# A change to a kernel

A Trainium2 kernel in Tile for eight cores. Each change is traced through the code before it is run; then its result is given, and at the end why.

## The inputs

From the reference program:

~~~python
kernel_name = 'mk_adj_preln_d1_adj_r2_330335'
_drawn_inputs = setup_float32
def setup_float32(seed: int=0):
    np.random.seed(seed)
    _w = jnp.asarray
    def _rec_inputs():
        import jax
        import jax.numpy as jnp
        _gk = jax.random.key(0)
        x = -0.003407 + 1.001 * jax.random.normal(jax.random.fold_in(_gk, 1), (64, 128, 128), jnp.float32)
        _a = jax.random.bernoulli(jax.random.fold_in(_gk, 2), 0.015625, (64, 128, 128))
        _a = jnp.logical_or(_a, jnp.swapaxes(_a, -1, -2))
        _a = jnp.logical_or(_a, jnp.eye(128, dtype=bool))
        _af = _a.astype(jnp.float32)
        _af = _af * jax.random.uniform(jax.random.fold_in(_gk, 3), (64, 128, 128), jnp.float32, 0.05, 1)
        adj = _af
        return (x, adj)
    x, adj = _rec_inputs()
    def _L0_gnn_setup():
        import jax, jax.numpy as jnp
        import numpy as np
        B, S, H, HID = (1, 512, 128, 128)
        LN_EPS = 1e-05
        def _layernorm(y, gamma, beta):
            mu = jnp.mean(y, axis=-1, keepdims=True)
            var = jnp.mean(jnp.square(y - mu), axis=-1, keepdims=True)
            return (y - mu) * jax.lax.rsqrt(var + LN_EPS) * gamma + beta
        key = jax.random.key(0)
        ks = jax.random.split(key, 8)
        x = jax.random.normal(ks[0], (B, S, H), dtype=jnp.float32)
        adj = jax.random.uniform(ks[1], (B, S, S), dtype=jnp.float32)
        W1 = jax.random.normal(ks[2], (2 * H, HID), dtype=jnp.float32) / np.sqrt(2 * H)
        b1 = jnp.zeros((HID,), dtype=jnp.float32)
        W2 = jax.random.normal(ks[3], (HID, HID), dtype=jnp.float32) / np.sqrt(HID)
        b2 = jnp.zeros((HID,), dtype=jnp.float32)
        gamma = jnp.ones((HID,), dtype=jnp.float32)
        beta = jnp.zeros((HID,), dtype=jnp.float32)
        return {'x': x, 'adj': adj, 'W1': W1, 'b1': b1, 'W2': W2, 'b2': b2, 'gamma': gamma, 'beta': beta}
    _L0_gnn_all = _L0_gnn_setup()
    _L0_gnn_in = {k: v for k, v in _L0_gnn_all.items() if k in ('W1', 'b1', 'W2', 'b2', 'gamma', 'beta')}
    del _L0_gnn_all
    return {'x': x, 'adj': adj, 'L0_gnn_W1': _L0_gnn_in['W1'], 'L0_gnn_b1': _L0_gnn_in['b1'], 'L0_gnn_W2': _L0_gnn_in['W2'], 'L0_gnn_b2': _L0_gnn_in['b2'], 'L0_gnn_gamma': _L0_gnn_in['gamma'], 'L0_gnn_beta': _L0_gnn_in['beta']}
def setup_float32(seed=0):
    import zlib
    import numpy as np
    out = dict(_drawn_inputs(seed))
    spreads = {'L0_gnn_b1': (0.0, 0.1),
     'L0_gnn_b2': (0.0, 0.1),
     'L0_gnn_gamma': (1.0, 0.2),
     'L0_gnn_beta': (0.0, 0.1)}
    factors = {}
    for name, (base, spread) in spreads.items():
        noise = np.random.default_rng([zlib.crc32(name.encode()), seed]).standard_normal(out[name].shape)
        drawn = base * np.exp(spread * noise) if base else spread * noise
        out[name] = jnp.asarray(drawn.astype(out[name].dtype))
    for name, factor in factors.items():
        out[name] = (out[name] * factor).astype(out[name].dtype)
    return out
def setup_inputs():
    return {k: jnp.asarray(v).astype(jnp.bfloat16) for k, v in setup_float32(0).items()}
~~~

## The kernel

This version passes the check below.

~~~python
from contextlib import ExitStack
from concourse import mybir
from concourse.bass import MemoryType
from concourse.libnrt import PhysicalAddress
from concourse.replica_groups import get_dma_mask_from_physical, logical_to_physical_core_id
BF = mybir.dt.bfloat16
F32 = mybir.dt.float32
I32 = mybir.dt.int32
U16 = mybir.dt.uint16
ALU = mybir.AluOpType
ACT = mybir.ActivationFunctionType
AX = mybir.AxisListType
LN_EPS = 1e-5
def input_shard_spec():
    c = ("core_a", "core_b", "hbm")
    return {"x": (c, None, None), "adj": (c, None, None)}
def kernel(tc, ins, outs):
    nc = tc.nc
    x, adj = ins["x"], ins["adj"]
    W1, b1, W2, b2 = ins["L0_gnn_W1"], ins["L0_gnn_b1"], ins["L0_gnn_W2"], ins["L0_gnn_b2"]
    gamma, beta = ins["L0_gnn_gamma"], ins["L0_gnn_beta"]
    out = outs[0]
    NB, T = 8, 6
    V = 16 - T
    BIG = float(1 << 23)
    NORM = [(0, 2), (2, 4), (4, 8)]
    SEND = [(0, 2), (2, 4), (4, 6), (6, 8)]
    with ExitStack() as es:
        const = es.enter_context(tc.sbuf_pool(name="const", bufs=1))
        work = es.enter_context(tc.sbuf_pool(name="work", bufs=2))
        deep = es.enter_context(tc.sbuf_pool(name="deep", bufs=3))
        keep = es.enter_context(tc.sbuf_pool(name="keep", bufs=8))
        dram = es.enter_context(tc.tile_pool(name="dram", bufs=1, space=MemoryType.DRAM))
        psb = es.enter_context(tc.psum_pool(name="psb", bufs=2))
        ps1 = es.enter_context(tc.psum_pool(name="ps1", bufs=1))
        def ctile(name, shape, dt):
            return const.tile(shape, dt, name=name)
        x_sb = ctile("x_sb", [128, NB, 128], BF)
        a_sb = ctile("a_sb", [128, NB, 128], BF)
        w1_sb = ctile("w1_sb", [128, 2, 128], BF)
        w2_sb = ctile("w2_sb", [128, 128], BF)
        rows = ctile("rows", [128, 3, 128], BF)
        cols = ctile("cols", [128, 2], BF)
        for n, (lo, hi) in enumerate(NORM):
            nc.sync.dma_start(out=x_sb[:, lo:hi, :], in_=x[lo:hi].rearrange("b i h -> i b h"))
            eng = nc.scalar if n < 2 else nc.sync
            eng.dma_start(out=a_sb[:, lo:hi, :], in_=adj[lo:hi].rearrange("b i j -> i b j"))
            if n == 0:
                nc.sync.dma_start(out=w1_sb[:], in_=W1[:, :].rearrange("(c h) k -> h c k", c=2))
        nc.sync.dma_start(out=w2_sb[:], in_=W2[:, :])
        def iota(t, pattern, base, cm):
            nc.gpsimd.iota(t[:], pattern=pattern, base=base, channel_multiplier=cm,
                           allow_small_or_imprecise_dtypes=True)
        jrow = ctile("jrow", [128, 128], F32)
        iota(jrow, [[-1, 128]], (1 << 23) + 127, 0)
        ident = ctile("ident", [128, 128], BF)
        nc.gpsimd.memset(ident[:], 0.0)
        nc.gpsimd.affine_select(out=ident[:], in_=ident[:], compare_op=ALU.not_equal, fill=1.0,
                                base=0, pattern=[[-1, 128]], channel_multiplier=1)
        jcol = ctile("jcol", [128, 1], F32)
        iota(jcol, [[0, 1]], 127 * 512, -512)
        nc.gpsimd.dma_start(out=rows[:, 0, :], in_=b2[:].partition_broadcast(128))
        nc.gpsimd.dma_start(out=cols[:, 0:1], in_=b1[:].unsqueeze(1))
        nc.gpsimd.dma_start(out=cols[:, 1:2], in_=b2[:].unsqueeze(1))
        for n, v in enumerate((gamma, beta)):
            nc.gpsimd.dma_start(out=rows[:, 1 + n, :], in_=v[:].partition_broadcast(128))
        ecol = ctile("ecol", [128, 1], F32)
        iota(ecol, [[0, 1]], 0, 1)
        vrow = ctile("vrow", [128, V], F32)
        iota(vrow, [[1, V]], 0, 0)
        tri = ctile("tri", [128, 128], BF)
        nc.gpsimd.memset(tri[:], 1.0)
        nc.gpsimd.affine_select(out=tri[:], in_=tri[:], compare_op=ALU.is_ge, fill=0.0,
                                base=0, pattern=[[1, 128]], channel_multiplier=-1)
        fld = ctile("fld", [128, NB, 2, 17], BF)
        nc.gpsimd.memset(fld[:], 0.0)
        H = ctile("H", [128, NB, 129], BF)
        nc.gpsimd.memset(H[:, :, 0:1], 1.0)
        every = ctile("every", [128, 8, NB, 128], BF)
        eps = ctile("eps", [128, 1], F32)
        nc.vector.memset(eps[:], LN_EPS)
        ones = ctile("ones", [128, 1], BF)
        nc.vector.memset(ones[:], 1.0 / 128)
        hT = ctile("hT", [128, NB, 128], BF)
        hh = ctile("hh", [128, NB, 2, 128], BF)
        key = ctile("key", [128, NB, 128], F32)
        key2 = ctile("key2", [128, NB, 128], F32)
        mx = ctile("mx", [128, NB, 16], F32)
        sh = ctile("sh", [128, NB, 16], I32)
        sh16 = sh[:].bitcast(U16).rearrange("p b (t c) -> p b t c", c=2)
        adjs = sh[:].bitcast(BF).rearrange("p b (t c) -> p b t c", c=2)[:, :, :, 1]
        sa = ctile("sa", [128, NB], F32)
        xp = ctile("xp", [128, NB, 128], F32)
        def jr(b, t):
            return fld[:, b, 0, t:t + 1]
        def fields(sl, ss):
            nc.vector.tensor_scalar(sh[:, sl, ss], mx[:, sl, ss].bitcast(I32), 9, None,
                                    op0=ALU.logical_shift_left)
            nc.vector.tensor_copy(fld[:, sl, 0, ss], sh16[:, sl, ss, 0])
        stats = {}
        def norm_a(g):
            lo, hi = NORM[g]
            n_b = hi - lo
            st = work.tile([128, 4, 6], F32, name="st")
            mv = work.tile([128, 4, 2], F32, name="mv")
            rs = work.tile([128, 2, 4], F32, name="rs")
            stats[g] = mv, rs
            for n in range(n_b):
                nc.vector.bn_stats(st[:, n, :], x_sb[:, lo + n, :])
            for n in range(n_b):
                nc.vector.bn_aggr(mv[:, n, :], st[:, n, :])
            nc.scalar.activation(rs[:, 0, 0:n_b], mv[:, 0:n_b, 1], ACT.Sqrt, bias=eps[:])
        def norm_b(g):
            lo, hi = NORM[g]
            n_b = hi - lo
            mv, rs = stats[g]
            nc.vector.reciprocal(rs[:, 0, 0:n_b], rs[:, 0, 0:n_b])
            nc.vector.scalar_tensor_tensor(rs[:, 1, 0:n_b], mv[:, 0:n_b, 0], -1.0, rs[:, 0, 0:n_b],
                                           op0=ALU.mult, op1=ALU.mult)
            xn = work.tile([128, 4, 128], BF, name="xn")
            pT = ps1.tile([128, 4, 128], BF, name="pT", tag="O")
            for n in range(n_b):
                if g < 2:
                    nc.scalar.activation(xn[:, n, :], x_sb[:, lo + n, :], ACT.Identity,
                                         scale=rs[:, 0, n:n + 1], bias=rs[:, 1, n:n + 1])
                else:
                    nc.gpsimd.tensor_scalar(xn[:, n, :], x_sb[:, lo + n, :], rs[:, 0, n:n + 1],
                                            rs[:, 1, n:n + 1], op0=ALU.mult, op1=ALU.add)
                nc.tensor.transpose(pT[:, n, :], xn[:, n, :], ident[:])
            nc.scalar.activation(hT[:, lo:hi, :], pT[:, 0:n_b, :], ACT.Relu)
            pH = ps1.tile([128, 4, 2, 128], F32, name="pH", tag="Y")
            for n in range(n_b):
                nc.tensor.matmul(pH[:, n], lhsT=hT[:, lo + n, :], rhs=w1_sb[:], start=True, stop=True)
            nc.scalar.activation(hh[:, lo:hi], pH[:, 0:n_b], ACT.Copy)
        def top(g):
            lo, hi = NORM[g]
            nc.vector.scalar_tensor_tensor(key[:, lo:hi, :], a_sb[:, lo:hi, :].bitcast(U16), 128.0,
                                           jrow[:].unsqueeze(1).to_broadcast([128, hi - lo, 128]),
                                           op0=ALU.mult, op1=ALU.add)
            for b in range(lo, hi):
                nc.vector.max(mx[:, b, 0:8], key[:, b, :])
            fields(slice(lo, hi), slice(0, 8))
        jB = {}
        def indices(lo, hi):
            n = (hi - lo) * T
            pJ = ps1.tile([128, 128], BF, name="pJ", tag="O")
            jf = work.tile([128, 4 * T], BF, name="jf")
            nc.vector.tensor_copy(jf[:, 0:n].rearrange("p (b t) -> p b t", t=T), fld[:, lo:hi, 0, 0:T])
            nc.tensor.transpose(pJ[0:n, :], jf[:, 0:n], ident[:])
            jT = work.tile([4 * T, 128], BF, name="jT")
            nc.scalar.activation(jT[0:n, :], pJ[0:n, :], ACT.Copy)
            jd = dram.tile([4 * T, 128], BF, name=f"jd{lo}")
            nc.sync.dma_start(out=jd[0:n, :], in_=jT[0:n, :])
            for b in range(lo, hi):
                jB[b] = keep.tile([128, T, 128], BF, name="jB")
                nc.sync.dma_start(out=jB[b][:].rearrange("p t i -> p (t i)"),
                                  in_=jd[(b - lo) * T:(b - lo + 1) * T, :]
                                  .rearrange("t i -> (t i)").partition_broadcast(128))
        w2c = ctile("w2c", [128, 128], BF)
        w2g = ctile("w2g", [128, 129], BF)
        nc.gpsimd.memset(w2g[:, 128:129], 0.0)
        b2g = ctile("b2g", [128, 128], F32)
        b1c = ctile("b1c", [128, 1], F32)
        b2c = ctile("b2c", [128, 1], F32)
        m2 = ctile("m2", [128, 2], F32)
        def weights():
            nc.vector.reduce_sum(m2[:, 0:1], w2_sb[:], axis=AX.X)
            nc.vector.reduce_sum(m2[:, 1:2], rows[:, 0, :], axis=AX.X)
            nc.vector.tensor_scalar(m2[:], m2[:], 1.0 / 128, None, op0=ALU.mult)
            nc.vector.tensor_scalar(w2c[:], w2_sb[:], m2[:, 0:1], None, op0=ALU.subtract)
            nc.gpsimd.tensor_copy(b1c[:], cols[:, 0:1])
            nc.gpsimd.tensor_scalar(b2c[:], cols[:, 1:2], m2[:, 1:2], None, op0=ALU.subtract)
            nc.gpsimd.tensor_tensor(w2g[:, 0:128], w2c[:], rows[:, 1, :], op=ALU.mult)
            nc.gpsimd.tensor_scalar(b2g[:], rows[:, 0, :], m2[:, 1:2], None, op0=ALU.subtract)
            nc.gpsimd.tensor_tensor(b2g[:], b2g[:], rows[:, 1, :], op=ALU.mult)
        def cuts(n):
            return [(lo, min(lo + 4, n)) for lo in range(0, n, 4)]
        def front(n, jcols, pre, jb=None):
            P = deep.tile([128, 8, 128], BF, name="P")
            if jb is None:
                pA = ps1.tile([128, 8, 128], BF, name="pA", tag="W")
                for t in range(n):
                    nc.tensor.transpose(pA[:, t, :], jcols(t).to_broadcast([128, 128]), ident[:])
                jb = pA
            nc.vector.tensor_scalar(P[:, 0:n, :], jb[:, 0:n, :], jcol[:], None, op0=ALU.is_equal)
            h = deep.tile([128, 8, 128], BF, name="h")
            sq = deep.tile([128, 8, 128], BF, name="sq")
            pP = psb.tile([128, 8, 128], F32, name="pP", tag="P")
            for lo, hi in cuts(n):
                pre(pP, P, lo, hi)
            nc.scalar.activation(h[:, 0:n, :], pP[:, 0:n, :], ACT.Relu, bias=b1c[:])
            pY = ps1.tile([128, 8, 128], F32, name="pY", tag="Y")
            for lo, hi in cuts(n):
                nc.tensor.matmul(pY[:, lo:hi, :], lhsT=w2c[:], rhs=h[:, lo:hi, :], start=True, stop=True)
            nc.scalar.activation(sq[:, 0:n, :], pY[:, 0:n, :], ACT.Square, bias=b2c[:])
            pV = pP[:, 7, :]
            for t in range(n):
                nc.tensor.matmul(pV[:, t:t + 1], lhsT=sq[:, t, :], rhs=ones[:], start=True, stop=True)
            sd = deep.tile([128, 8], F32, name="sd")
            nc.scalar.activation(sd[:, 0:n], pV[:, 0:n], ACT.Sqrt, bias=eps[:])
            return h, sd
        def weigh(n, h, sd, aw, sw):
            nc.vector.reciprocal(sd[:, 0:n], sd[:, 0:n])
            w = deep.tile([128, 8], BF, name="w")
            nc.vector.scalar_tensor_tensor(w[:, 0:n], aw, 1.0, sd[:, 0:n], op0=ALU.mult, op1=ALU.mult,
                                           accum_out=sw)
            pW = ps1.tile([128, 8, 128], BF, name="pW", tag="W")
            for t in range(n):
                nc.tensor.transpose(pW[:, t, :], w[:, t:t + 1].to_broadcast([128, 128]), ident[:])
            return w, pW
        def weighted(n, h, pW):
            wh = deep.tile([128, 8, 128], BF, name="wh")
            nc.vector.tensor_tensor(wh[:, 0:n, :], pW[:, 0:n, :], h[:, 0:n, :], op=ALU.mult)
            return wh
        state = {}
        def S1(b):
            def pre(pP, P, lo, hi):
                nc.tensor.matmul(pP[:, lo:hi, :], lhsT=w1_sb[:, 0, :],
                                 rhs=hT[:, b, :].unsqueeze(1).to_broadcast([128, hi - lo, 128]),
                                 start=True, stop=False)
                nc.tensor.matmul(pP[:, lo:hi, :], lhsT=hh[:, b, 1, :], rhs=P[:, lo:hi, :],
                                 start=False, stop=True)
            state[b] = front(T, lambda t: jr(b, t), pre, jB.get(b))
        def S2(b):
            h, sd = state[b]
            sw = keep.tile([128, 1], F32, name="sw")
            state[b] = h, weigh(T, h, sd, adjs[:, b, 0:T], sw[:])[1], sw
        def S3(b):
            h, pW, sw = state[b]
            wh = weighted(T, h, pW)
            whs = keep.tile([128, 3, 128], BF, name="whs")
            nc.gpsimd.tensor_tensor(whs[:], wh[:, 0:3, :], wh[:, 3:6, :], op=ALU.add)
            state[b] = whs, sw
        E = ctile("E", [128, NB, 128], BF)
        ET = ctile("ET", [128, NB, 128], BF)
        Y2 = ctile("Y2", [128, NB, 130], BF)
        sel = ctile("sel", [128, 4, NB, V], F32)
        F = ctile("F", [128, NB, 2, V + 1], F32)
        rk = ctile("rk", [128, NB], F32)
        av = ctile("av", [128, NB], F32)
        jv = ctile("jv", [128, NB], BF)
        c2 = ctile("c2", [128, NB], BF)
        def second(sl):
            for b in range(sl.start, sl.stop):
                nc.vector.match_replace(key2[:, b, :], mx[:, b, 0:8], key[:, b, :], 0.0)
                nc.vector.max(mx[:, b, 8:16], key2[:, b, :])
        def counts(sl):
            nc.vector.tensor_scalar(sel[:, 0, sl], mx[:, sl, T:16], BIG + 128, None, op0=ALU.is_ge)
            with nc.allow_low_precision("integers below 17"):
                nc.vector.reduce_sum(c2[:, sl], sel[:, 0, sl], axis=AX.X)
            fields(sl, slice(8, 16))
            nc.scalar.activation(fld[:, sl, 1, T:16], adjs[:, sl, T:16], ACT.Copy)
        def prefix(sl):
            for lo in range(sl.start, sl.stop, 4):
                pE = ps1.tile([128, 4, 128], F32, name="pE", tag="O")
                for n in range(4):
                    nc.tensor.matmul(pE[:, n, :], lhsT=c2[:, lo + n:lo + n + 1].to_broadcast([128, 128]),
                                     rhs=tri[:], start=True, stop=True)
                nc.vector.tensor_scalar(H[:, lo:lo + 4, 1:129], pE[:], ecol[:], None, op0=ALU.is_le)
            pO2 = ps1.tile([128, NB], F32, name="pO2", tag="O")
            nc.tensor.matmul(pO2[:, sl], lhsT=tri[:], rhs=c2[:, sl], start=True, stop=True)
            nc.vector.tensor_tensor(fld[:, sl, 0, 16], pO2[:, sl], c2[:, sl], op=ALU.subtract)
            nc.vector.tensor_tensor(ET[:, sl], H[:, sl, 0:128], H[:, sl, 1:129], op=ALU.subtract)
            pE2 = ps1.tile([128, NB, 128], BF, name="pE2", tag="O")
            for b in range(sl.start, sl.stop):
                nc.tensor.transpose(pE2[:, b, :], ET[:, b, :], ident[:])
            nc.scalar.activation(E[:, sl], pE2[:, sl], ACT.Copy)
            pF = ps1.tile([128, NB, 2, V + 1], F32, name="pF", tag="O")
            for b in range(sl.start, sl.stop):
                nc.tensor.matmul(pF[:, b], lhsT=E[:, b, :], rhs=fld[:, b, :, T:17], start=True, stop=True)
            nc.scalar.activation(F[:, sl], pF[:, sl], ACT.Copy)
        def entries(sl):
            m = sl.stop - sl.start
            nc.vector.tensor_scalar(rk[:, sl], F[:, sl, 0, V], -1.0, ecol[:], op0=ALU.mult, op1=ALU.add)
            nc.vector.tensor_tensor(sel[:, 1, sl], vrow[:].unsqueeze(1).to_broadcast([128, m, V]),
                                    rk[:, sl].unsqueeze(2).to_broadcast([128, m, V]), op=ALU.is_equal)
            nc.vector.tensor_tensor(sel[:, 2, sl], sel[:, 1, sl], F[:, sl, 0, 0:V], op=ALU.mult)
            with nc.allow_low_precision("7-bit integers, times 512"):
                nc.vector.reduce_sum(jv[:, sl], sel[:, 2, sl], axis=AX.X)
            nc.vector.tensor_tensor(sel[:, 3, sl], sel[:, 1, sl], F[:, sl, 1, 0:V], op=ALU.mult)
            nc.vector.reduce_sum(av[:, sl], sel[:, 3, sl], axis=AX.X)
        def residual(sl):
            nc.vector.reduce_sum(sa[:, sl], adjs[:, sl, :], axis=AX.X)
            for b in range(sl.start, sl.stop):
                nc.gpsimd.tensor_scalar(xp[:, b, :], rows[:, 2, :], sa[:, b:b + 1], None, op0=ALU.mult)
                nc.gpsimd.tensor_tensor(xp[:, b, :], xp[:, b, :], x_sb[:, b, :], op=ALU.add)
        def edges1(sl):
            lo, hi = sl.start, sl.stop
            def pre(pP, P, t0, t1):
                for t in range(t0, t1):
                    nc.tensor.matmul(pP[:, t, :], lhsT=hh[:, lo + t, 0, :], rhs=E[:, lo + t, :],
                                     start=True, stop=False)
                    nc.tensor.matmul(pP[:, t, :], lhsT=hh[:, lo + t, 1, :], rhs=P[:, t, :],
                                     start=False, stop=True)
            state["e"] = front(hi - lo, lambda t: jv[:, lo + t:lo + t + 1], pre)
        def edges2(sl):
            h, sd = state["e"]
            junk = work.tile([128, 1], F32, name="junk")
            w, pW = weigh(sl.stop - sl.start, h, sd, av[:, sl], junk[:])
            state["e"] = h, w, pW
        def edges3(sl):
            h, w, pW = state["e"]
            m = sl.stop - sl.start
            wh = weighted(m, h, pW)
            nc.vector.tensor_copy(Y2[:, sl, 128], w[:, 0:m])
            pY2 = ps1.tile([128, m, 128], F32, name="pY2", tag="O")
            for t in range(m):
                nc.tensor.matmul(pY2[:, t, :], lhsT=wh[:, t, :], rhs=w2g[:, 0:128], start=True, stop=True)
            nc.scalar.activation(Y2[:, sl, 0:128], pY2[:], ACT.Copy)
        mine = ctile("mine", [128, NB, 128], BF)
        def final(b):
            whs, sw = state[b]
            pO = ps1.tile([128, 129], F32, name="pO", tag="O")
            nc.tensor.matmul(pO[:], lhsT=ET[:, b, :], rhs=Y2[:, b, 0:129], start=True, stop=False)
            for t in range(3):
                nc.tensor.matmul(pO[:], lhsT=whs[:, t, :], rhs=w2g[:], start=False, stop=(t == 2))
            t0 = work.tile([128, 128], F32, name="t0")
            s1 = work.tile([128, 1], F32, name="s1")
            nc.vector.tensor_tensor(s1[:], sw[:], pO[:, 128:129], op=ALU.add)
            nc.vector.scalar_tensor_tensor(t0[:], b2g[:], s1[:], pO[:, 0:128], op0=ALU.mult, op1=ALU.add)
            nc.gpsimd.tensor_tensor(mine[:, b, :], t0[:], xp[:, b, :], op=ALU.add)
        out_v = out[:, :, :].rearrange("(r b) i l -> i r b l", r=8)
        g0, g1 = slice(0, 4), slice(4, 8)
        al = slice(0, NB)
        manual = es.enter_context(tc.manual_schedule(engines={mybir.EngineType.DVE}))
        norm_a(0)
        top(0)
        norm_b(0)
        norm_a(1)
        weights()
        S1(0)
        top(1)
        norm_b(1)
        indices(2, 4)
        S1(1)
        norm_a(2)
        top(2)
        norm_b(2)
        indices(4, 8)
        nc.gpsimd.memset(every[:].bitcast(I32), 0)
        S2(0)
        second(g0)
        S1(2)
        S3(0)
        S2(1)
        second(g1)
        S3(1)
        S1(3)
        counts(al)
        S2(2)
        prefix(al)
        S3(2)
        S1(4)
        residual(al)
        S2(3)
        S3(3)
        entries(al)
        S1(5)
        S2(4)
        S3(4)
        with tc.collective(replica_groups=[list(range(8))], shared_outs=[every[:]], sems=len(SEND)) as cc:
            def send(n, last):
                for arm in tc.SwitchCoreId([mybir.EngineType.Pool]):
                    rank = arm.logical % 8
                    if rank:
                        if n is not None:
                            lo, hi = SEND[n]
                            dst = logical_to_physical_core_id(arm.logical - rank, arm.node_id_4, trn_type="TRN2")
                            pa = PhysicalAddress.from_phys(dst)
                            cc.remote_dma(every[:, rank, lo:hi, :], mine[:, lo:hi, :], remote_sem=cc.sems[n],
                                          pid=pa.pnc, routing_id=pa.rid,
                                          dma_engine_mask=get_dma_mask_from_physical(arm.pa.phys, dst))
                    else:
                        if n == 0:
                            cc.wait_entry_barrier(synchronizes=[every[:]])
                        inc = 0
                        for lg in range(1, 8):
                            src = logical_to_physical_core_id(arm.logical + lg, arm.node_id_4, trn_type="TRN2")
                            inc += get_dma_mask_from_physical(src, arm.pa.phys).bit_count()
                        if last is not None:
                            lo, hi = SEND[last]
                            cc.wait_inc(cc.sems[last], inc, acquire=[every[:, :, lo:hi, :]])
                if n is not None:
                    lo, hi = SEND[n]
                    nc.sync.dma_start(out=out_v[:, 0, lo:hi, :], in_=mine[:, lo:hi, :])
                if last is not None:
                    lo, hi = SEND[last]
                    for b in range(lo, hi):
                        nc.sync.dma_start(out=out_v[:, 1:8, b, :], in_=every[:, 1:8, b, :])
            edges1(g0)
            S2(5)
            S3(5)
            S1(6)
            edges2(g0)
            edges3(g0)
            edges1(g1)
            S2(6)
            S3(6)
            final(0)
            final(1)
            S1(7)
            send(0, None)
            edges2(g1)
            edges3(g1)
            final(2)
            final(3)
            send(1, 0)
            S2(7)
            S3(7)
            final(4)
            final(5)
            send(2, 1)
            final(6)
            final(7)
            send(3, 2)
            send(None, 3)
~~~

## The check

Each version is built for the chip and then run in the instruction-level simulator with its race detector on. The run must end, and the outputs must be finite and agree with the reference within bounds. A version can fail by a data race, a semaphore race, a deadlock, NaN or inf, wrong values, a read of memory that it has not written, or a refusal by the build. The simulator fills memory that was never written with NaN and refuses most reads of bytes that still belong to an earlier tile. Tile gives a tile its slot at its first write; tiles of one tag take their slots in the order in which the code first writes them, while other ready work may be reordered; a deadlock over slots is found when the kernel is built.

## Change 1, to the kernel above

~~~diff
--- before.py
+++ after.py
@@ -28,10 +28,11 @@
     with ExitStack() as es:
         const = es.enter_context(tc.sbuf_pool(name="const", bufs=1))
         work = es.enter_context(tc.sbuf_pool(name="work", bufs=2))
-        deep = es.enter_context(tc.sbuf_pool(name="deep", bufs=3))
+        deep = es.enter_context(tc.sbuf_pool(name="deep", bufs=4))
         keep = es.enter_context(tc.sbuf_pool(name="keep", bufs=8))
         dram = es.enter_context(tc.tile_pool(name="dram", bufs=1, space=MemoryType.DRAM))
         psb = es.enter_context(tc.psum_pool(name="psb", bufs=2))
+        ps3 = es.enter_context(tc.psum_pool(name="ps3", bufs=3))
         ps1 = es.enter_context(tc.psum_pool(name="ps1", bufs=1))
         def ctile(name, shape, dt):
             return const.tile(shape, dt, name=name)
@@ -128,10 +129,11 @@
                                             rs[:, 1, n:n + 1], op0=ALU.mult, op1=ALU.add)
                 nc.tensor.transpose(pT[:, n, :], xn[:, n, :], ident[:])
             nc.scalar.activation(hT[:, lo:hi, :], pT[:, 0:n_b, :], ACT.Relu)
-            pH = ps1.tile([128, 4, 2, 128], F32, name="pH", tag="Y")
-            for n in range(n_b):
-                nc.tensor.matmul(pH[:, n], lhsT=hT[:, lo + n, :], rhs=w1_sb[:], start=True, stop=True)
-            nc.scalar.activation(hh[:, lo:hi], pH[:, 0:n_b], ACT.Copy)
+            for q in range(0, n_b, 2):
+                pH = psb.tile([128, 2, 2, 128], F32, name="pH", tag="Y")
+                for n in range(2):
+                    nc.tensor.matmul(pH[:, n], lhsT=hT[:, lo + q + n, :], rhs=w1_sb[:], start=True, stop=True)
+                nc.scalar.activation(hh[:, lo + q:lo + q + 2], pH[:], ACT.Copy)
         def top(g):
             lo, hi = NORM[g]
             nc.vector.scalar_tensor_tensor(key[:, lo:hi, :], a_sb[:, lo:hi, :].bitcast(U16), 128.0,
@@ -174,7 +176,8 @@
             nc.gpsimd.tensor_scalar(b2g[:], rows[:, 0, :], m2[:, 1:2], None, op0=ALU.subtract)
             nc.gpsimd.tensor_tensor(b2g[:], b2g[:], rows[:, 1, :], op=ALU.mult)
         def cuts(n):
-            return [(lo, min(lo + 4, n)) for lo in range(0, n, 4)]
+            m = (n + 1) // 2
+            return [(0, m), (m, n)]
         def front(n, jcols, pre, jb=None):
             P = deep.tile([128, 8, 128], BF, name="P")
             if jb is None:
@@ -185,15 +188,15 @@
             nc.vector.tensor_scalar(P[:, 0:n, :], jb[:, 0:n, :], jcol[:], None, op0=ALU.is_equal)
             h = deep.tile([128, 8, 128], BF, name="h")
             sq = deep.tile([128, 8, 128], BF, name="sq")
-            pP = psb.tile([128, 8, 128], F32, name="pP", tag="P")
             for lo, hi in cuts(n):
+                pP = ps3.tile([128, 4, 128], F32, name="pP", tag="P")
                 pre(pP, P, lo, hi)
-            nc.scalar.activation(h[:, 0:n, :], pP[:, 0:n, :], ACT.Relu, bias=b1c[:])
-            pY = ps1.tile([128, 8, 128], F32, name="pY", tag="Y")
+                nc.scalar.activation(h[:, lo:hi, :], pP[:, 0:hi - lo, :], ACT.Relu, bias=b1c[:])
             for lo, hi in cuts(n):
-                nc.tensor.matmul(pY[:, lo:hi, :], lhsT=w2c[:], rhs=h[:, lo:hi, :], start=True, stop=True)
-            nc.scalar.activation(sq[:, 0:n, :], pY[:, 0:n, :], ACT.Square, bias=b2c[:])
-            pV = pP[:, 7, :]
+                pY = psb.tile([128, 4, 128], F32, name="pY", tag="Y")
+                nc.tensor.matmul(pY[:, 0:hi - lo, :], lhsT=w2c[:], rhs=h[:, lo:hi, :], start=True, stop=True)
+                nc.scalar.activation(sq[:, lo:hi, :], pY[:, 0:hi - lo, :], ACT.Square, bias=b2c[:])
+            pV = ps1.tile([128, 8], F32, name="pV", tag="V")
             for t in range(n):
                 nc.tensor.matmul(pV[:, t:t + 1], lhsT=sq[:, t, :], rhs=ones[:], start=True, stop=True)
             sd = deep.tile([128, 8], F32, name="sd")
@@ -215,10 +218,10 @@
         state = {}
         def S1(b):
             def pre(pP, P, lo, hi):
-                nc.tensor.matmul(pP[:, lo:hi, :], lhsT=w1_sb[:, 0, :],
+                nc.tensor.matmul(pP[:, 0:hi - lo, :], lhsT=w1_sb[:, 0, :],
                                  rhs=hT[:, b, :].unsqueeze(1).to_broadcast([128, hi - lo, 128]),
                                  start=True, stop=False)
-                nc.tensor.matmul(pP[:, lo:hi, :], lhsT=hh[:, b, 1, :], rhs=P[:, lo:hi, :],
+                nc.tensor.matmul(pP[:, 0:hi - lo, :], lhsT=hh[:, b, 1, :], rhs=P[:, lo:hi, :],
                                  start=False, stop=True)
             state[b] = front(T, lambda t: jr(b, t), pre, jB.get(b))
         def S2(b):
@@ -288,9 +291,9 @@
             lo, hi = sl.start, sl.stop
             def pre(pP, P, t0, t1):
                 for t in range(t0, t1):
-                    nc.tensor.matmul(pP[:, t, :], lhsT=hh[:, lo + t, 0, :], rhs=E[:, lo + t, :],
+                    nc.tensor.matmul(pP[:, t - t0, :], lhsT=hh[:, lo + t, 0, :], rhs=E[:, lo + t, :],
                                      start=True, stop=False)
-                    nc.tensor.matmul(pP[:, t, :], lhsT=hh[:, lo + t, 1, :], rhs=P[:, t, :],
+                    nc.tensor.matmul(pP[:, t - t0, :], lhsT=hh[:, lo + t, 1, :], rhs=P[:, t, :],
                                      start=False, stop=True)
             state["e"] = front(hi - lo, lambda t: jv[:, lo + t:lo + t + 1], pre)
         def edges2(sl):
@@ -322,42 +325,41 @@
         out_v = out[:, :, :].rearrange("(r b) i l -> i r b l", r=8)
         g0, g1 = slice(0, 4), slice(4, 8)
         al = slice(0, NB)
-        manual = es.enter_context(tc.manual_schedule(engines={mybir.EngineType.DVE}))
-        norm_a(0)
-        top(0)
-        norm_b(0)
-        norm_a(1)
-        weights()
-        S1(0)
-        top(1)
-        norm_b(1)
-        indices(2, 4)
-        S1(1)
-        norm_a(2)
-        top(2)
+        with tc.manual_schedule(engines={mybir.EngineType.DVE}):
+            norm_a(0)
+            top(0)
+            norm_b(0)
+            norm_a(1)
+            S1(0)
+            weights()
+            top(1)
+            norm_b(1)
+            indices(2, 4)
+            S1(1)
+            norm_a(2)
+            top(2)
+            second(slice(0, 2))
         norm_b(2)
         indices(4, 8)
         nc.gpsimd.memset(every[:].bitcast(I32), 0)
         S2(0)
-        second(g0)
         S1(2)
         S3(0)
         S2(1)
-        second(g1)
+        S1(3)
         S3(1)
-        S1(3)
+        second(slice(2, 8))
         counts(al)
         S2(2)
         prefix(al)
+        S1(4)
         S3(2)
-        S1(4)
         residual(al)
         S2(3)
         S3(3)
         entries(al)
         S1(5)
         S2(4)
-        S3(4)
         with tc.collective(replica_groups=[list(range(8))], shared_outs=[every[:]], sems=len(SEND)) as cc:
             def send(n, last):
                 for arm in tc.SwitchCoreId([mybir.EngineType.Pool]):
@@ -388,26 +390,27 @@
                     for b in range(lo, hi):
                         nc.sync.dma_start(out=out_v[:, 1:8, b, :], in_=every[:, 1:8, b, :])
             edges1(g0)
+            S3(4)
+            edges2(g0)
+            edges3(g0)
+            S1(6)
             S2(5)
             S3(5)
-            S1(6)
-            edges2(g0)
-            edges3(g0)
+            final(0)
             edges1(g1)
+            final(1)
             S2(6)
-            S3(6)
-            final(0)
-            final(1)
             S1(7)
             send(0, None)
             edges2(g1)
             edges3(g1)
+            S3(6)
             final(2)
             final(3)
+            S2(7)
             send(1, 0)
-            S2(7)
+            final(4)
             S3(7)
-            final(4)
             final(5)
             send(2, 1)
             final(6)
~~~

### Trace

1. The hunks, in order.
 - Pools: `deep` goes from 3 to 4 buffers. A new PSUM pool `ps3` has 3.
 - `norm_b`: `pH` becomes `[128, 2, 2, 128]` F32 in `psb`, tag "Y", one tile per pair of blocks.
 - `cuts`: two halves, split at `(n + 1) // 2`.
 - `front`: `pP` is one tile per half from `ps3`, `pY` one per half from `psb`, and `pV` a tile of its own, tag "V".
 - The two `pre` functions: local indices into `pP`.
 - Call order: the manual DVE schedule closes after `second(slice(0, 2))`. `weights()` moves behind `S1(0)`, `second` is split 0:2 and 2:8, and the S and edge stages are interleaved differently.

2. PSUM banks. `ps3` "P" is 4*128*4 = 2048 bytes, one bank, times 3. `psb` "Y" holds `pH` at 2*2*128*4 = 2048 and `pY` at 2048, so one bank times 2. `ps1` has "O" (largest tile 2048), "W" (8*128*2 = 2048) and "V", one bank each. The sum is 3 + 2 + 3 = 8. The Trainium skill gives 8 banks of 2 KiB per partition, so it fits exactly. `psb` no longer has a tag "P". No space fault.

3. SBUF. `deep` holds `P`, `h`, `sq` and `wh` at 2048 bytes each, plus small `sd` and `w`. One more buffer adds a little over 8 KiB. `every`, the largest constant, is 8*8*128*2 = 16 KiB. The growth is small against about 208 KiB usable.

4. Do the cuts cover the data? For n = 6, m = 3 gives (0,3) and (3,6). For n = 4, m = 2 gives (0,2) and (2,4). In `S1`, `pP[:, 0:3, :]` receives 384 fp32 columns, then `P[:, 3:6, :]` feeds the second half at the same local offset. The relu writes `h[:, lo:hi, :]`. In `edges1`, t = 2 writes `pP[:, 0, :]` and t = 3 writes `pP[:, 1, :]`. All in range, and each matmul stays in one bank.

5. Accumulation bits. In `edges1` the column groups in a bank run one after another: start for t, stop for t, then t+1. The start of t+1 clears the bits of the whole bank, but group t is already finished and its data stays. In `S1` there is one group per tile. `pV` columns are single matmuls with start and stop. Closed by `start=True, stop=True`.

6. `norm_b` pairs: NORM lengths are 2, 2 and 4, so q takes 0, or 0 and 2. For g = 2, q = 2 writes `hh[:, 6:8]` from `hT` blocks 6 and 7. The shapes `[128, 2, 2, 128]` agree on both sides. Closed.

7. The manual-schedule block. The order is `norm_a(0)`, `top(0)`, `norm_b(0)`, `norm_a(1)`, `S1(0)`, `weights()`. What does `S1(0)` read? `hT` and `hh` for block 0 come from `norm_b(0)`, `jr(0, t)` from `top(0)`, and `w1_sb` from a DMA. In `front` it also reads `bias=b1c[:]`, `lhsT=w2c[:]` and `bias=b2c[:]`.

8. Who writes those three before `S1(0)`? The only writers are in `weights()`: `nc.vector.tensor_scalar(w2c[:], ...)`, `nc.gpsimd.tensor_copy(b1c[:], ...)` and `nc.gpsimd.tensor_scalar(b2c[:], ...)`. The `ctile` lines only declare the tiles. No memset touches them; the nearby memset is on `w2g[:, 128:129]`. The old order called `weights()` directly before `S1(0)`; the new one calls it directly after.

9. Could dependency tracking put the writes first? Dependencies follow the order in which the code issues accesses. With the reads first, the later writes are write-after-read and must follow them. Reordering of ready work therefore cannot rescue the order. Since a tile gets its slot at its first write, `b1c`, `w2c` and `b2c` have no slot when `S1(0)` reads them. This is a read of memory nothing has written, on every schedule. Such bytes hold only the simulator's NaN fill.

10. `second` and key readers. `second(slice(0, 2))` follows `top(0)`, so `mx` and `key` for 0:2 exist. `second(slice(2, 8))` follows `top(1)` and `top(2)`. `counts(al)` comes after both. `entries(al)` follows `prefix(al)`, and `edges1(g0)` follows `entries`. Closed.

11. Tag "W", one slot. `S2(4)` writes `pW`, then `edges1(g0)` asks for `pA` before `S3(4)` reads `pW`. `pA` waits for `S3(4)`'s multiply, which needs only existing data and may run ahead because DVE is no longer manual there. `wh` of block 4 is written before `wh` of `edges3(g0)` in code order. No cycle.

12. A second place: `S2(6)`, `S1(7)`, `edges2(g1)`, `edges3(g1)`, `S3(6)`. The `pW` of `edges2(g1)` needs the slot of block 6's `pW`, released by the multiply in `S3(6)`. That multiply first-writes a `wh` which stands after the `wh` of `edges3(g1)` in code order, and that one needs the `pW` of `edges2(g1)`. With first writes of one tag kept in code order, this closes a cycle despite four `wh` slots. It is a slot deadlock, a second serious fault, located much later in the code.

13. The tail. `send(0, None)` follows `final(0)` and `final(1)`. `final(2)` and `final(3)` precede `send(1, 0)`, `final(4)` and `final(5)` precede `send(2, 1)`, and the sends and their waits are unchanged. `final(4)` reads `state[4]` from `S3(4)` and `Y2[:, 4]` from `edges3(g1)`, both earlier. No new semaphore fault.

14. Weighing. Two faults remain: the read of `w2c`, `b1c` and `b2c` before any write in the first `S1`, and the `wh`/`pW` cycle near the end. The first is met at the first stage the code issues and holds on every schedule. The second could be reported first only if the builder lets a read of a slotless tile through, which the printed lines do not show. The forecast is a failure as a read of never-written memory, with a slot deadlock as the alternative.

Verdict before the run: it reads memory that it has not written, or goes out of bounds (chance of passing: 3 in 100).

### Result

The version deadlocked.

~~~text
concourse.bass_interp.DeadlockException: Deadlock detected!
Tile pW_1357 (needed by I-1358, InstMatmult from kernel.py::212) is waiting for a slot of tag 'W' of pool 'ps1' (bufs=1); all of that tag's slots are held by pW_805.
If the tiles on a line above must be live at the same time, raise bufs= for their tag or give some of them another tag.
Core 0, ins I-1359, InstMatmult from kernel.py::212 deadlocked waiting for instruction I-1358, InstMatmult from kernel.py::212 to start in instruction I-1359
Core 0, ins I-1360, InstMatmult from kernel.py::212 deadlocked waiting for instruction I-1358, InstMatmult from kernel.py::212 to start in instruction I-1360
Core 0, ins I-1363, InstTensorTensor from kernel.py::216 deadlocked waiting for instruction I-1358, InstMatmult from kernel.py::212 to complete in instruction I-1363
Core 0, ins I-1363, InstTensorTensor from kernel.py::216 deadlocked waiting for instruction I-1359, InstMatmult from kernel.py::212 to complete in instruction I-1363
Core 0, ins I-1363, InstTensorTensor from kernel.py::216 deadlocked waiting for instruction I-1361, Inst
~~~

## Trying a fix

Step 12 found this: pW_1357, whose four transposes begin at I-1358, is `edges2(g1)`'s; pW_805 is `S2(6)`'s. I-1363 is the `wh` multiply of `edges3(g1)`. The message is cut at its end. Step 8's unwritten `b1c`, `w2c` and `b2c` are mended too.

~~~diff
--- before.py
+++ after.py
@@ -331,6 +331,6 @@
             norm_b(0)
             norm_a(1)
+            weights()
             S1(0)
-            weights()
             top(1)
             norm_b(1)
@@ -403,7 +403,7 @@
             S1(7)
             send(0, None)
+            S3(6)
             edges2(g1)
             edges3(g1)
-            S3(6)
             final(2)
             final(3)
~~~

`S3(6)` now writes its `wh` before that of `edges3(g1)`, so it frees the "W" slot without waiting on a later tile. `weights()` writes all three operands before `S1(0)`. The other early request, `pA` of `edges1(g0)` before `S3(4)`, needs only a `wh` that comes first in order. PSUM stays at 8 banks. The remaining risk is a fault hidden behind the build deadlock, such as one in the shortened manual schedule. Chance of passing: 86 in 100.

The patched version passed the check.

The pass confirms that the slot cycle is gone; the patched version was not run on a chip. The patch cures the cycle, giving up only the place of `S3(6)` behind `edges3(g1)`; straight after `S2(6)` is another place for it. Moving `weights()` back before `S1(0)` mends the read that step 8 found in the code. No run tested either move alone, so the need for that second one is not shown by a run.

## Why change 1 failed

The deciding rule is in the check's text: tiles of one tag are first written in code order, and a deadlock over slots is found at the build. Tag 'W' has one slot and the order of the `wh` tiles binds across calls, so four `wh` slots do not help. Before the change `S3(6)` stood directly after `S2(6)` and both stood before `edges2(g1)`, which kept the two orders in agreement.

On a chip. The build stops while the instructions are being ordered, so no program exists and nothing reaches a chip.

The trace in hindsight. Step 12 was right about the cycle. Step 14 went wrong: it ranked the unwritten read first because it "is met at the first stage the code issues". That took code position for detection order. The check's text says that "a deadlock over slots is found when the kernel is built", and it gives the NaN fill of never-written memory to the simulator. Step 14 also let the cycle be reported first "only if the builder lets a read of a slotless tile through", an assumption about behaviour that the printed lines do not show.

The read in steps 7 to 9 is real in the code, but no run shows what the check would have said of it alone.

To carry over. When stages are reordered around a tag that is short of slots, check that the release of each tile does not first-write a tile of another tag queued behind a user of the tile that waits for that slot. With one slot, as here, that is the next tile of the tag. When two faults are found, rank a slot cycle that stops the build above any fault that only a run can show, and mend both.
